# A change to a kernel

A Trainium2 kernel in raw Bass. Each change is traced through the code before it is run; then its result is given, and at the end why.

## The inputs

The reference program's inputs, by name, type and shape:

~~~text
x: float32 [6250, 128]
src: int32 [200000]
dst: int32 [200000]
edge_weight: float32 [200000]
L0_gnn_weight: float32 [3, 128, 128]
L0_gnn_w_ih: float32 [384, 128]
L0_gnn_w_hh: float32 [384, 128]
L0_gnn_b_ih: float32 [384]
L0_gnn_b_hh: float32 [384]
L1_gnn_W0: float32 [128, 128]
L1_gnn_b0: float32 [128]
L1_gnn_W1: float32 [128, 128]
L1_gnn_b1: float32 [128]
L1_gnn_W2: float32 [128, 128]
L1_gnn_b2: float32 [128]
~~~

## The kernel

This version passes the check below. Parts that the changes do not touch are left out, as marked.

~~~python
from contextlib import ExitStack
import concourse.bass as bass
from concourse import mybir
F32 = mybir.dt.float32
I32 = mybir.dt.int32
I16 = mybir.dt.int16
F16 = mybir.dt.float16
BF16 = mybir.dt.bfloat16
ALU = mybir.AluOpType
ACT = mybir.ActivationFunctionType
P = 128
N_NODES = 6250
N_EDGES = 200000
N_LAYERS = 3
# ... lines 15 to 22 left out
TILES = -(-N_NODES // P)
NODES = TILES * P
FULL = N_NODES // P
TAIL = N_NODES - FULL * P
GROUPS = 14
GW = NODES // GROUPS
SUB = GW // 4
PARTS = GW // SUB
STRIPS = NODES // SUB
WIDE = TILES + 1
ROW = TILES * SUB
SIZE = STRIPS * P * ROW
SLAB_TILES = [(0, 13), (13, 25), (25, 37), (37, 49)]
SLABS = len(SLAB_TILES)
SH = 13
RUN = 100
RUN_SPANS = 4
ROW_BUFS = 10
RUN_PAIRS = RUN_SPANS * 112
RUN_LENGTHS = [RUN, RUN, RUN, RUN // 2]
RUN_STARTS = [0, RUN, 2 * RUN, 3 * RUN]
RUNS = len(RUN_LENGTHS)
REST = RUN_PAIRS - (RUNS - 1) * P
assert 2 * REST == P
# ... lines 47 to 52 stand in the diff
SLOTS = P
SHARE = SLOTS // WIN
OWN = SHARE - 1
LANES = 112
GATHERS = NODES // WIN // LANES
# ... lines 58 to 63 left out
assert LAST_LEAP * LEAP + REACH == N_EDGES and REACH >= LEAP + SHARE
AHEAD_SPANS = 4
BATCH = 8
BUFS = 2
# ... lines 68 to 71 left out
SPAN = WIN * LANES
STRIP_BATCHES = SUB // WIN // BATCH
STRIPS_PER_GATHER = SPAN // SUB
BATCHES = STRIPS_PER_GATHER * STRIP_BATCHES
GATES_AT = 1
FIRST_BATCH = 1
PAIRS = GROUPS // 2
PT = TILES // PAIRS
# ... lines 80 to 82 left out
EB = 125
BLOCKS = N_EDGES // EB
CHUNK = 4
CHUNKS = [(c, min(CHUNK, TILES - c)) for c in range(0, TILES, CHUNK)]
NC = len(CHUNKS)
SECOND_BANKS = [1, 2, 3, 5] * 3 + [1]
THIRD_BANKS = [6, 7, 6, 7, 0, 6, 7, 0, 6, 7, 6, 7, 6]
def gnn_program(nc, x, src, dst, firsts, nodes, edges, edge_weight, gnn_w, w_ih, w_hh, b_ih, b_hh,
                W0, b0, W1, b1, W2, b2, out):
    ctx = ExitStack()
    with ctx:
        def sb(name, shape, dt=F32):
            return ctx.enter_context(nc.sbuf_tensor(name, shape, dt))
        def sem(name):
            return ctx.enter_context(nc.semaphore(name))
# ... lines 98 to 101 left out
        y_rows = nc.dram_tensor("y_rows", [P * TILES, P], F32).ap()
# ... lines 103 to 108 left out
        xT = sb("xT", [P, NODES])
# ... lines 110 to 113 left out
        Y = sb("Y", [P, TILES, P])
        ring_flat = sb("ring", [P, (WIN * STRIPS_PER_GATHER + 1) * ROW])[:, :]
        ident = sb("ident", [P, P])
# ... lines 117 to 124 left out
        gw = sb("gw", [P, N_LAYERS, P])
# ... lines 126 to 131 left out
        bcur = sb("bcur", [P, 1])
# ... lines 133 to 143 left out
        x_tops = sb("x_tops", [P, GROUPS])
# ... lines 145 to 147 left out
        scale = sb("scale", [P, 1], I32)
        unscale = sb("unscale", [P, 1], I32)
# ... lines 150 to 160 left out
        run_base = sb("run_base", [P, WIN, RUNS])
# ... lines 162 to 175 left out
        earlier = sb("earlier", [EB, EB])
# ... lines 177 to 192 left out
        w_r, same, both, junk = (fallback(i) for i in range(2, 6))
        tjunk = fallback(6, F32, STRIPS - 1)
        ps = ctx.enter_context(nc.psum_tensor("ps", [P, 8, 512], F32))
# ... lines 196 to 214 left out
        s_wtp = sem("s_wtp")
# ... lines 216 to 220 left out
        s_ye1 = sem("s_ye1")
# ... lines 222 to 247 left out
        s_mark = sem("s_mark")
        s_tops = sem("s_tops")
# ... lines 250 to 288 left out
        s_run = [sem(f"s_run{i}") for i in range(RUNS)]
        s_runs = sem("s_runs")
        s_list = [sem(f"s_list{i}") for i in range(RUNS)]
        s_mask = sem("s_mask")
        s_rows = sem("s_rows")
# ... lines 294 to 299 stand in the diff
        s_fgv = sem("s_fgv")
        s_fn = sem("s_fn")
        s_slab_h = [sem(f"s_slab_h{i}") for i in range(2 * HALVES)]
        s_used_h = sem("s_used_h")
        s_act = sem("s_act")
# ... lines 305 to 315 left out
        OWN_TILES = 4
# ... lines 317 to 325 left out
        START = 1
# ... lines 327 to 335 left out
        MASK_STEPS = WIN + 3
        def sc_base(l):
            return SC_FIRST + SC * (l - 1) if l else 0
        def y_base(l, per_first):
            return per_first + NC * (l - 1) if l else 0
# ... lines 341 to 344 left out
        counts_at = [SLABS // 2 * PARTS * SH * SUB, 0]
        counts_size = HALVES * PARTS * HH * SUB // 2
# ... lines 347 to 351 left out
        y_flat = Y[:, :, :].rearrange("p t f -> p (t f)")
# ... lines 353 to 366 left out
        run_at = [SLABS * PARTS * SH * SUB + sum(run_sizes[:i]) for i in range(5)]
        assert run_at[-1] <= (WIN * STRIPS_PER_GATHER + 1) * ROW
        run_rows, run_sums, run_edges, run_weights = (ring_flat[:, run_at[i]:run_at[i + 1]] for i in range(4))
        run_rows = run_rows.rearrange("p (b f) -> p b f", f=P)
        run_sums = run_sums.rearrange("p (s d f) -> p s d f", s=RUNS, d=WIN)
        run_edges = run_edges.rearrange("p (e k) -> p e k", k=3)
        run_weights = run_weights.rearrange("p (d e) -> p d e", d=WIN)
# ... lines 374 to 376 left out
        def run_cols(run):
            return slice(RUN_STARTS[run], RUN_STARTS[run] + RUN_LENGTHS[run])
# ... lines 379 to 383 left out
        def every_window(iota, width):
            return iota[:, :].rearrange("p (o x t) -> p o x t", o=1, t=2).to_broadcast([P, BATCH, width // 2, 2])
# ... lines 386 to 393 left out
        def sources_of(par):
            return edges_now[:, par, :, 0:1].rearrange("p e o -> p (e o)").bitcast(I32)
        def psum_unit(a):
            return ps[:, 2 * a:2 * a + 2, 0:2 * TILES * UNIT].rearrange("p d (k j h) -> p d k j h", k=2, j=UNIT)
        AGG_BANK, COLUMN_BANK, RZ_BANK, IH_BANK = 4, 5, 6, 7
        agg_span = aggS[0][:, 0:SPAN]
        def natural(v):
            return v.rearrange("p (q d j) -> p q j d", d=WIN, j=UNIT)
        def in_units(v):
# ... lines 403 to 410 stand in the diff
        def group(t, g):
            return t[:, bass.ds(g * GW, GW)]
        def tile_cols(t, n=1):
            return slice(t * P, (t + n) * P)
        block = ctx.enter_context(nc.Block())
        @block.sync
        def _(sp):
# ... lines 418 to 423 left out
            sp.dma_start(gw[:, :, :], gnn_w.rearrange("l i o -> i l o")).then_inc(s_in, 16)
            sp.wait_ge(s_wsrc, 2 * 16 * WIN)
            sp.wait_ge(s_pad, 1)
            sp.dma_start(Y[:, 0:FULL, :], x[0:FULL * P, :].rearrange("(t p) f -> p t f", p=P)).then_inc(s_xin, 16)
            sp.dma_start(Y[0:TAIL, FULL, :], x[FULL * P:N_NODES, :]).then_inc(s_xin, 16)
            def layer_streams(adj, first, layers):
                with sp.Fori(0, layers) as l:
                    with sp.Fori(0, GROUPS) as g:
                        n = (first + l) * GROUPS + g
                        for s, (h0, h1) in enumerate(SLAB_TILES):
                            sp.wait_ge(s_used, SLABS * n + s + 1)
                            sp.dma_start(slab(s)[:, :, 0:h1 - h0, :].rearrange("p u h c -> p u (h c)"),
                                         strips(adj)[:, bass.ds(PARTS * g, PARTS), h0 * SUB:h1 * SUB])\
                              .then_inc(s_slab[s], 16)
            def dense_slab(layer, g, s):
                h0, h1 = SLAB_TILES[s]
                sp.wait_ge(s_used, SLABS * (layer * DENSE + g) + s + 1)
# ... lines 441 to 451 left out
            def store_strips(i, weighted):
                for par in range(2):
                    for b in range(STRIPS_PER_GATHER):
# ... lines 455 to 462 left out
                        else:
                            sp.sem_inc(s_sw[STRIPS_PER_GATHER * par + b], 16)
# ... lines 465 to 468 left out
            def spans_done():
# ... lines 470 to 477 left out
                for buf in range(2):
                    sp.wait_ge(s_near[buf], 16 * ((GATHERS + 4 - buf) // 2))
# ... lines 480 to 484 left out
            with sp.If(fits):
# ... lines 486 to 494 left out
                for s in range(SLABS // 2, SLABS):
                    dense_slab(0, 0, s)
                dense_streams(0, 1)
                spans_done()
                sp.dma_start(resT, x_keep).then_inc(s_kept, 16)
# ... lines 500 to 506 stand in the diff
                for r in range(2):
                    for s in range(HALVES):
                        sp.wait_ge(s_used, SLABS * (N_LAYERS - 1) * DENSE + HALVES * r + s + 1)
                        stream_counts(0, 0, r, s)
                for use, (s, r) in enumerate((s, r) for s in range(HALVES) for r in range(2)):
# ... lines 512 to 523 stand in the diff
                        store_pair(i - 2)
                store_pair(PAIRS - 2)
                t0 = PT * (PAIRS - 1)
                for c, (k0, k1) in enumerate(OUT_CHUNKS):
                    full = min(t0 + k1, FULL) - t0
                    sp.wait_ge(s_norm1, START + t0 + k1)
# ... lines 530 to 532 left out
                sp.wait_ge(s_out, 16 * (PAIRS + 2))
            with sp.Else():
                spans_done()
                sp.wait_ge(s_fgv, START + GV * GATHERS)
                sp.dma_start(xT[:, :], x_keep).then_inc(s_kept, 16)
                sp.wait_ge(s_zfill, 1)
                for adj in (adj_w, adj_c):
                    for u in range(STRIPS):
                        sp.dma_start(adj[u * P * ROW:(u + 1) * P * ROW].rearrange("(p e) -> p e", p=P),
                                     ring_flat[:, 0:ROW]).then_inc(s_zero, 16)
                with sp.Fori(0, BLOCKS) as b:
                    edges = bass.ds(b * EB, EB)
# ... lines 545 to 563 left out
                sp.wait_ge(s_out, 16 * NC)
        @block.gpsimd
        def _(pool):
            pool.iota(bases[:, :, :], pattern=[[1, WIN], [SPAN, GATHERS + AHEAD_SPANS]], base=0, channel_multiplier=WIN,
                      allow_small_or_imprecise_dtypes=True).then_inc(s_bases, 1)
            pool.iota(run_base[:, :, :], pattern=[[1, WIN], [WIN * P, RUNS]], base=(GATHERS - RUN_SPANS) * SPAN,
                      channel_multiplier=WIN, allow_small_or_imprecise_dtypes=True).then_inc(s_rbase, 1)
# ... lines 571 to 574 left out
            pool.memset(ident[:, :], 0.0).then_inc(s_const, 1)
            pool.memset(earlier[:, :], 1.0).then_inc(s_const, 1)
            pool.wait_ge(s_const, 2)
            pool.affine_select(out=ident[:, :], in_=ident[:, :], compare_op=ALU.not_equal, fill=1.0,
                               base=0, pattern=[[-1, P]], channel_multiplier=1).then_inc(s_const, 1)
            pool.affine_select(out=earlier[:, :], in_=earlier[:, :], compare_op=ALU.is_gt, fill=0.0,
                               base=0, pattern=[[-1, EB]], channel_multiplier=1).then_inc(s_const, 1)
            pool.iota(thresholds[:, :], pattern=[[SUB, STRIPS - 1]], base=SUB, channel_multiplier=0,
                      allow_small_or_imprecise_dtypes=True).then_inc(s_const, 1)
            pool.iota(row_id[:, :], pattern=[[0, 1]], base=0, channel_multiplier=1,
                      allow_small_or_imprecise_dtypes=True).then_inc(s_const, 1)
# ... lines 586 to 671 left out
            def prepare_spans(i):
                for par in range(2):
# ... lines 674 to 676 left out
                    pool.sem_inc(s_mark_pool, 1)
                    add_own(t + 1, 1 - par)
                    take_places(t + 2, par)
                    if isinstance(t, int) and 0 <= t + 2 - (GATHERS - RUN_SPANS) < RUN_SPANS:
                        run = t + 2 - (GATHERS - RUN_SPANS)
                        pool.tensor_scalar(span_take[:, run:run + 1], take_now[:, 0:1], float(N_EDGES - RUN), None, ALU.min)\
                            .then_inc(s_start, 1)
                        pool.wait_ge(s_start, run + 1)
# ... lines 685 to 691 left out
                    for d, k in enumerate(FETCH_AT):
                        pool.wait_ge(s_bmm, UNITS * (BUFS + BATCHES * t + k))
                        pool.sem_inc(s_mark_pool, 1)
# ... lines 695 to 698 left out
                    pool.sem_inc(s_mark_pool, 1)
                    gather_near(1 - par)
            def deal_takes():
                whole = (RUNS - 1) * P
# ... lines 703 to 705 left out
                for half in range(2):
                    pool.dma_start(run_take[half * REST:(half + 1) * REST, RUNS - 1:RUNS],
                                   takes[whole:RUN_PAIRS].rearrange("(p o) -> p o", o=1)).then_inc(s_dealt, 16)
            def gather_runs():
                pool.wait_ge(s_dealt, 48)
                pool.tensor_scalar(run_take[REST:P, RUNS - 1:RUNS], run_take[REST:P, RUNS - 1:RUNS], float(RUN // 2), None, ALU.add)\
                    .then_inc(s_half, 1)
                pool.wait_ge(s_half, 1)
                for run in range(RUNS):
                    pool.indirect_dma_start(out=run_nodes[:, run_cols(run)], out_offset=None,
                                            in_=nodes.rearrange("(e o) -> e o", o=1),
                                            in_offset=bass.IndirectOffsetOnAxis(ap=run_take[:, run:run + 1], axis=0))\
                        .then_inc(s_run[run], 16)
            with pool.Fori(0, GATHERS // 2 - 3) as i:
# ... lines 720 to 723 left out
            for buf in range(2):
                pool.wait_ge(s_near[buf], 16 * ((GATHERS + 4 - buf) // 2))
            def fetch_rows(layer):
                pool.wait_ge(s_rows, 16 * (layer + 1))
                for i in range(ROUNDS):
                    if i >= ROW_BUFS:
                        pool.wait_ge(s_acc, WIN * (ROUNDS * layer + i - ROW_BUFS + 1))
                    elif layer:
                        pool.wait_ge(s_acc, WIN * ROUNDS * layer)
                    pool.indirect_dma_start(out=run_rows[:, i % ROW_BUFS, :], out_offset=None, in_=y_rows,
# ... lines 734 to 739 stand in the diff
                for b in range(STRIPS_PER_GATHER):
                    pool.wait_ge(s_sh[b], 16 * (1 + GATHERS))
                for run in range(RUNS):
                    pool.indirect_dma_start(out=run_edges[:, run_cols(run), :].bitcast(I32).rearrange("p e k -> p (e k)"),
                                            out_offset=None, in_=edges,
# ... lines 745 to 752 stand in the diff
                    pool.wait_ge(s_bv, START + BV * (b + 1))
                    pool.sem_inc(s_mark_pool, 1)
                    for adj, val, s in ((adj_w, w_sum, s_scw), (adj_c, count, s_scc)):
                        pool.indirect_dma_start(out=adj.rearrange("(e o) -> e o", o=1),
                                                out_offset=bass.IndirectOffsetOnAxis(ap=cell[:, 0:1], axis=0),
                                                in_=val[:, :], in_offset=None, compute_op=ALU.add).then_inc(s, 16)
                    pool.wait_ge(s_scw, 16 * (b + 1))
                    pool.wait_ge(s_scc, 16 * (b + 1))
                    pool.sem_inc(s_scattered, 1)
        @block.tensor
        def _(pe):
            pe.sem_inc(s_used, SLABS)
            pe.sem_inc(s_used_h, 2 * HALVES)
            pe.sem_inc(s_evac, FREE)
            pe.sem_inc(s_act, FREE)
            pe.sem_inc(s_gate, FREE)
            for s in (s_gv, s_rz, s_n, s_ye, s_ye1, s_bv, s_scattered, s_frz, s_fgv, s_fn, s_fev, s_fgate, s_norm0, s_norm1):
                pe.sem_inc(s, START)
            pe.sem_inc(s_bmm, UNITS * BUFS)
            pe.sem_inc(s_bev, EV * UNITS)
            for s in (*s_sw, *s_sh):
                pe.sem_inc(s, 16)
            pe.sem_inc(s_cent, AHEAD)
            pe.wait_ge(s_const, N_CONST)
            def node_major(layer, w):
                for j, (c, n) in enumerate(CHUNKS):
                    pe.wait_ge(s_ye, START + NC * layer + max(j - 1, 0))
                    for k in range(n):
                        to, xt = ps[:, 6 + j % 2, k * P:(k + 1) * P], xT[:, tile_cols(c + k)]
                        if w is None:
                            mm = pe.transpose(to, xt, ident[:, :])
                        else:
                            mm = pe.matmul(to, xt, w, start=True, stop=True)
                    mm.then_inc(s_yp, 1)
                pe.wait_ge(s_ye, START + NC * layer + NC)
                pe.sem_inc(s_mark_pe, 1)
            def node_chunks(layer, lo, hi, banks):
                for j in range(lo, hi):
                    c, n = CHUNKS[j]
                    users = [i for i in range(j) if banks[i] == banks[j]]
                    if users:
                        pe.wait_ge(s_ye, START + NC * (layer - 1) + users[-1] + 1)
                    if layer == 1:
                        pe.wait_ge(s_fgv, START + GV * min(((c + n) * P - 1) // SPAN + 1, GATHERS))
                    else:
                        pe.wait_ge(s_gv, START + GV * (((c + n) * P - 1) // GW + 1))
                    for k in range(n):
                        mm = pe.transpose(ps[:, banks[j], k * P:(k + 1) * P], xT[:, tile_cols(c + k)], ident[:, :])
                    mm.then_inc(s_yp, 1)
            def aggregate(n, bank, last=True, slabs=range(SLABS), chunks_of=None, chunks_in_bank=0,
                          skipped=0):
                pe.wait_ge(s_evac, n + 1)
                for s in slabs:
                    h0, h1 = SLAB_TILES[s]
                    pe.wait_ge(s_slab[s], 16 * (n - skipped + 1))
                    for h in range(h0, h1):
                        if chunks_of is not None and (h % CHUNK == 0 or h == h0):
                            pe.wait_ge(s_ye, START + NC * (chunks_of - 1) + max(h // CHUNK + 1, chunks_in_bank))
                        mm = pe.matmul(ps[:, bank, 0:GW], Y[:, h, :], slab(s)[:, :, h - h0, :],
                                       start=(h == 0), stop=(last and h == TILES - 1))
                    mm.then_inc(s_used, 1)
# ... lines 814 to 938 left out
            def flip_sums(p, banks):
# ... lines 940 to 946 left out
                else:
                    pe.wait_ge(s_ye1, START + 4 * PT)
                for bank, (k0, k1) in zip(banks, PAIR_CHUNKS):
                    for k in range(k0, k1):
                        mm = pe.transpose(ps[:, bank, (k - k0) * P:(k - k0 + 1) * P], xT[:, tile_cols(PT * p + k)],
                                          ident[:, :])
                mm.then_inc(s_flip0, 1)
            def first_messages(lo, hi):
                for c in range(lo, hi):
                    p, part = divmod(c, 2)
# ... lines 957 to 959 left out
                    if before:
                        q, earlier_part = divmod(before[-1], 2)
                        pe.wait_ge(s_ye1, START + PT * q + PAIR_CHUNKS[earlier_part][1])
                    elif bank < 2:
                        pe.wait_ge(s_evac, FREE + 2 * GROUPS + bank - 1)
                    elif bank >= 6:
                        pe.wait_ge(s_norm0, START + PT * (PAIRS - 2))
                    elif bank in (2, 3):
                        pe.wait_ge(s_rz, START + 2 * 2 * GROUPS)
                    elif bank in (4, 5):
                        pe.wait_ge(s_norm0, START + PT * (PAIRS - 1))
                    for k in range(k0, k1):
                        mm = pe.matmul(ps[:, bank, (k - k0) * P:(k - k0 + 1) * P], xT[:, tile_cols(PT * p + k)], wcur[:, :],
                                       start=True, stop=True)
                    mm.then_inc(s_yp1, 1)
            def messages(l):
                pe.wait_ge(s_norm0, START + TILES)
                for j, (c, n) in enumerate(CHUNKS):
                    if j >= 6:
                        pe.wait_ge(s_ye1, START + y_base(l, TILES) + j - 5)
                    pe.wait_ge(s_act, FREE + (l - 1) * GROUPS + ((c + n) * P - 1) // GW + 1)
                    for k in range(n):
                        mm = pe.matmul(ps[:, 2 + j % 6, k * P:(k + 1) * P], xT[:, tile_cols(c + k)],
                                       wT[:, 2 * N_LAYERS + l, :], start=True, stop=True)
                    mm.then_inc(s_yp1, 1)
                    if j == 1:
                        pe.wait_ge(s_sc, sc_base(l) + 3)
                        pe.matmul(ps[:, 0, 0:1], w_top[:, :].to_broadcast([P, P]), x_top[:, :], start=True, stop=True)\
                          .then_inc(s_bnd, 1)
# ... lines 989 to 995 stand in the diff
                            for c0, c1 in PAIR_CHUNKS:
                                if k == c0 or h == h0 and c0 < k < c1:
                                    pe.wait_ge(s_ye1, START + max(PT * p + c1, 3 * PT if par else 2 * PT + 4))
                        elif fresh and h % CHUNK == 0:
                            pe.wait_ge(s_ye1, START + y_base(l, TILES) + h // CHUNK + 1)
                        for part in (Y_high, Y_low):
                            mm = pe.matmul(ps[:, par, 0:GW], part[:, h, :], counts_slab(par, s)[:, :, h - h0, :],
                                           start=(h == 0 and part is Y_high), stop=(h == TILES - 1 and part is Y_low))
                    mm.then_inc(s_used_h, 1)
# ... lines 1005 to 1010 stand in the diff
                    pe.wait_ge(s_add1, 2 * p + c - 1)
                k0, k1 = OUT_CHUNKS[c]
                for k in range(k0, k1):
                    mm = pe.transpose(ps[:, 4 + c, (k - k0) * P:(k - k0 + 1) * P], xT[:, tile_cols(PT * p + k)], ident[:, :])
                mm.then_inc(s_flip1, 1)
            def count_layers():
                for l in range(N_LAYERS - 1):
                    if l:
                        messages(l)
                    else:
                        halves_of_group(0, 0, 0, (0,), fresh=True)
                        flip_sums(PAIRS - 1, (6, 7))
                        first_messages(10, 12)
                        halves_of_group(0, 0, 1, (0,), fresh=True)
                        first_messages(12, 14)
                        for par in range(2):
# ... lines 1027 to 1050 stand in the diff
                    mm = pe.transpose(ps[:, COLUMN_BANK, kind * LANES:(kind + 1) * LANES], stage(v),
                                      ident[0:LANES, 0:LANES])
                mm.then_inc(s_colp, 1)
            def build_unit(n, buf, a):
                pe.wait_ge(s_bev, EV * (UNITS * n + a + 1))
                for w in range(a * UNIT, (a + 1) * UNIT):
                    for part in range(WPARTS):
                        for d in range(WIN):
                            slots = slice(d * SHARE, (d + 1) * SHARE)
                            sums = psum_unit(a)[:, d, :, w % UNIT, :]
                            if part == 0:
                                rhs = hot[slots, buf, w, 0:2, 0:TILES]
                            else:
                                rhs = hot[slots, buf, w, 1 + part, 0:TILES]
                                sums = sums[:, 1, :]
                            mm = pe.matmul(sums, hot_lo[slots, buf, w, :], rhs,
                                           start=(part == 0), stop=(part == WPARTS - 1))
                mm.then_inc(s_bmm, 1)
            def add_tiles(slot, lo, hi):
                for h in range(lo, hi):
                    mm = pe.matmul(ps[:, AGG_BANK, 0:SPAN], Y[:, h, :],
                                   strip_w[:, bass.ds(slot, 1), :, h, :].rearrange("p o b c -> p (o b) c"),
                                   start=(h == 0), stop=(h == TILES - 1))
                    if h == TILES - 1:
                        mm.then_inc(s_fagg, 1)
            def fused_gates(n):
# ... lines 1077 to 1080 left out
                for c in range(2):
                    half = ps[:, RZ_BANK, c * SPAN:(c + 1) * SPAN]
# ... lines 1083 to 1086 left out
            def turn_inputs(j):
# ... lines 1088 to 1092 left out
                for h in range(c, c + n):
                    mm = pe.transpose(ps[:, 6 + j % 2, (h - c) * P:(h - c + 1) * P], Y[:, h, :], ident[:, :])
                mm.then_inc(s_setp, 1)
# ... lines 1096 to 1182 left out
        def _(act):
# ... lines 1184 to 1290 left out
            def last_gru_layer():
                n0 = GROUPS
                first = len([j for j, (c, n) in enumerate(CHUNKS) if (c + n) * P <= (GROUPS - 2) * GW])
# ... lines 1294 to 1330 left out
                deviate(PAIRS - 2)
                first_highs(10, 12)
                keep_norm(PAIRS - 2, (4, 5))
                deviate(PAIRS - 1)
                first_highs(12, 14)
                keep_norm(PAIRS - 1, (6, 7))
            def rectify(l, i, par):
                g = 2 * i + par
# ... lines 1339 to 1346 stand in the diff
                act.wait_ge(s_stat1, STAT1 * p + STAT1_AT[c] + 2 * (k1 - k0))
                act.activation(deviations[:, k0:k1], moments[:, k0:k1, 1:2].rearrange("p k o -> p (k o)"), ACT.Sqrt,
                               bias=eps_t[:, 0:1]).then_inc(s_std1, 1)
                act.wait_ge(s_stat1, STAT1 * p + STAT1_AT[c + 1])
                for k in range(k0, min(k1, k_end)):
                    act.activation(res_tile(PT * p + k), res_tile(PT * p + k), ACT.Identity, bias=shifts[:, k:k + 1],
                                   scale=scales[:, k:k + 1]).then_inc(s_norm1, 1)
            def count_layers():
# ... lines 1355 to 1360 stand in the diff
                                           ps[:, 2 + j % 6, 0:n * P].rearrange("p (t f) -> p t f", f=P), ACT.Copy,
                                           scale=scale[:, 0:1].bitcast(F32)).then_inc(s_yh, 1)
                    else:
# ... lines 1364 to 1372 stand in the diff
                with act.Fori(1, PAIRS - 1) as i:
                    rectify(l, i, 0)
                    for c in range(2):
                        finish(i - 1, c)
                    rectify(l, i, 1)
# ... lines 1378 to 1385 stand in the diff
                act.activation(transposed, ps[:, COLUMN_BANK, 0:ROWS * LANES].rearrange("p (k w) -> p k w", k=ROWS), ACT.Copy)\
                   .then_inc(s_cola, 1)
            def fused_evac(n):
                act.wait_ge(s_fagg, n + 1)
                act.wait_ge(s_fgate, START + n)
                act.activation(by_unit(agg_span), natural(ps[:, AGG_BANK, 0:SPAN]), ACT.Copy).then_inc(s_fev, 1)
            def fused_sigmoids(n):
                act.wait_ge(s_fgate, START + n + 1)
                act.wait_ge(s_fgv, START + GV * n)
                for c, to in enumerate((r_t, z_t)):
                    act.activation(to[:, 0:SPAN], ps[:, RZ_BANK, c * SPAN:(c + 1) * SPAN], ACT.Sigmoid,
                                   bias=brz[:, c:c + 1]).then_inc(s_frz, 1)
# ... lines 1398 to 1400 left out
            def evac_span(t, par, use, n_gates):
                for k in range(BATCHES):
                    if isinstance(t, int):
                        j = BATCHES * t + k - X_AT
                        if 0 <= j < NC:
                            c, n = CHUNKS[j]
                            act.wait_ge(s_setp, j + 1)
                            act.activation(xT[:, tile_cols(c, n)], ps[:, 6 + j % 2, 0:n * P], ACT.Copy).then_inc(s_xt, 1)
                        if j == NC:
                            act.wait_ge(s_xt, NC)
                            act.dma_start(x_keep, xT[:, :]).then_inc(s_keep, 16)
# ... lines 1412 to 1421 left out
                    b, part = divmod(k, STRIP_BATCHES)
# ... lines 1423 to 1434 left out
            act.wait_ge(s_wtp, 1)
# ... lines 1436 to 1491 left out
        def _(dve):
# ... lines 1493 to 1627 left out
            def first_lows(lo, hi):
                for c in range(lo, hi):
# ... lines 1630 to 1632 left out
                    for k in range(k0, k1):
                        t = PT * p + k
                        dve.scalar_tensor_tensor(out=Y_low[:, t, :], in0=ps[:, Y_BANKS[c], (k - k0) * P:(k - k0 + 1) * P],
                                                 scalar=scales[:, t:t + 1], in1=Y_high[:, t, :], op0=ALU.mult,
                                                 op1=ALU.subtract).then_inc(s_ye1, 1)
            def last_gru_layer():
# ... lines 1639 to 1668 left out
                statistics(PAIRS - 2, (4, 5))
                first_lows(10, 12)
                statistics(PAIRS - 1, (6, 7))
                first_lows(12, 14)
            def finish(p, c):
                k0, k1 = OUT_CHUNKS[c]
                n, t0, done = k1 - k0, PT * p + k0, STAT1 * p + STAT1_AT[c]
# ... lines 1676 to 1680 left out
                dve.sem_inc(s_mark_dve, 1)
                for k in range(k0, k1):
                    dve.bn_stats(halves[:, k, :], res_tile(PT * p + k)).then_inc(s_stat1, 1)
                dve.wait_ge(s_stat1, done + n)
                dve.sem_inc(s_mark_dve, 1)
                for k in range(k0, k1):
                    dve.bn_aggr(moments[:, k, :], halves[:, k, :]).then_inc(s_stat1, 1)
                dve.wait_ge(s_std1, 2 * p + c + 1)
                dve.reciprocal(scales[:, k0:k1], deviations[:, k0:k1]).then_inc(s_stat1, 1)
# ... lines 1690 to 1696 stand in the diff
                        sc_step(l, 2, dve.tensor_reduce(w_top[:, :], w_abs[:, :], mybir.AxisListType.X, ALU.max))
                        dve.wait_ge(s_act, FREE + l * GROUPS)
# ... lines 1699 to 1704 stand in the diff
                                                     in0=ps[:, 2 + j % 6, 0:n * P].rearrange("p (t f) -> p t f", f=P),
# ... lines 1706 to 1717 stand in the diff
                    finish(PAIRS - 1, c)
                dve.wait_ge(s_stat1, STAT1 * PAIRS)
                for k in range(LAST_ACT, PT):
                    t = PT * (PAIRS - 1) + k
                    dve.tensor_scalar(res_tile(t), res_tile(t), scales[:, k:k + 1], shifts[:, k:k + 1], ALU.mult, ALU.add)\
# ... lines 1723 to 1725 left out
            def count_leaps(g):
                if not isinstance(g, int) or g:
                    dve.wait_ge(s_index, INDEX_STEPS * g)
                    dve.wait_ge(s_leap, g)
                if not isinstance(g, int) or g >= 2:
                    dve.wait_ge(s_steps, WIN * g)
                dve.tensor_scalar(counted[:, :], firsts_s[:, :], bases[:, 0, bass.ds(g, 1)], 0.0, ALU.is_lt, ALU.add,
                                  accum_out=n_leaps[:, :]).then_inc(s_leap, 1)
            def count_steps(g, buf, use):
                dve.wait_ge(s_near[buf], 16 * (use + 1))
                if not isinstance(g, int) or g:
                    dve.wait_ge(s_take, g)
                dve.wait_ge(s_leap, max(g, 1) + 1 if isinstance(g, int) else g + 1)
                for d in range(WIN):
                    if not isinstance(g, int) or g or d:
                        dve.wait_ge(s_steps, WIN * g + d)
                    dve.tensor_scalar(counted[:, 0:REACH], near[:, buf, :], bases[:, d, bass.ds(g, 1)], 0.0, ALU.is_lt,
                                      ALU.add, accum_out=steps_in[:, d:d + 1]).then_inc(s_steps, 1)
            def make_keys(t, par):
                made = [OWN_TILES]
                def key_step(ins):
                    made[0] += 1
                    ins.then_inc(s_key, 1)
                    dve.wait_ge(s_key, KEY_STEPS * t + made[0])
# ... lines 1750 to 1767 left out
            def first_columns():
                made = [0]
                def col_step(ins):
                    made[0] += 1
                    ins.then_inc(s_colv, 1)
                    dve.wait_ge(s_colv, made[0])
# ... lines 1774 to 1969 left out
~~~

## The check

Each version is built for the chip and then run in the instruction-level simulator with its race detector on. The run must end, and the outputs must be finite and agree with the reference within bounds. A version can fail by a data race, a semaphore race, a deadlock, NaN or inf, wrong values, a read of memory that it has not written, or a refusal by the build. The simulator fills memory that was never written with NaN and refuses most reads of bytes that still belong to an earlier tile. The race detector takes semaphore waits and drains, with what follows from them, as order. Queue order serves between TensorE's matmuls and transposes, except in the row-tile case below; on another engine it does not order a compute instruction's write after an earlier compute instruction's read, whatever the distance. It also counts as data races, when nothing orders them, two engines on one PSUM bank and 32-partition quadrant, reads included; two matmuls from different row tiles of one tiling mode into one bank and quadrant; and two Pool instructions in which different Q7 cores both read or both write the same 16 partitions, the cores being counted from each operand's start partition. A wait on an engine's compute instruction covers its earlier compute instructions. Most reads of SBUF or PSUM bytes last written under another tensor's name are refused, padding included.

## Change 1, to the kernel above

~~~diff
--- before.py
+++ after.py
@@ -47,6 +47,17 @@
 ROUNDS = sum(RUN_LENGTHS)
 SLOT_FIRST, SLOT_NEXT = 30, 33
 HALF_TILES = [(0, 25), (25, 49)]
+COUNT_GROUPS = GROUPS - 1
+ROWS_FROM = COUNT_GROUPS * GW
+SPLIT = 4
+QUARTER = RUN // SPLIT
+PICK_LANES = P // SPLIT
+PICK_LENGTHS = [QUARTER, RUN_LENGTHS[2], RUN_LENGTHS[3]]
+PICK_STARTS = [0, QUARTER, QUARTER + RUN_LENGTHS[2]]
+PICKS = len(PICK_LENGTHS)
+PICK_ROUNDS = sum(PICK_LENGTHS)
+PICK_BUFS = 9
+KEPT_FIRST = 28
 HALVES = len(HALF_TILES)
 HH = 25
 WIN = 2
@@ -294,6 +305,12 @@
         s_row = [sem(f"s_row{b}") for b in range(ROW_BUFS)]
         s_acc = sem("s_acc")
         s_flipr = sem("s_flipr")
+        s_picks = sem("s_picks")
+        s_pickl = sem("s_pickl")
+        s_pmask = sem("s_pmask")
+        s_yrows = sem("s_yrows")
+        s_prow = [sem(f"s_prow{b}") for b in range(PICK_BUFS)]
+        s_flipc = sem("s_flipc")
         s_fev = sem("s_fev")
         s_fgate = sem("s_fgate")
         s_frz = sem("s_frz")
@@ -403,8 +420,35 @@
             return v.rearrange("p (q j d) -> p q d j", d=WIN, j=UNIT)
         def by_unit(v):
             return v.rearrange("p (q j d) -> p q j d", d=WIN, j=UNIT)
-        Y_high = y_flat[:, 0:NODES // 2].bitcast(F16).rearrange("p (t f) -> p t f", f=P)
-        Y_low = y_flat[:, NODES // 2:NODES].bitcast(F16).rearrange("p (t f) -> p t f", f=P)
+        Y_parts = y_flat.bitcast(F16).rearrange("p (t k f) -> p t k f", k=2, f=P)
+        Y_high, Y_low = Y_parts[:, :, 0, :], Y_parts[:, :, 1, :]
+        pick_sizes = [PICKS * WIN * 2 * P, PICK_BUFS * P]
+        pick_at = [counts_at[0] + counts_size, counts_at[0] + counts_size + pick_sizes[0]]
+        assert pick_at[1] + pick_sizes[1] <= run_at[2]
+        pick_sums = ring_flat[:, pick_at[0]:pick_at[1]].rearrange("p (s d f) -> p s d f", s=PICKS, d=WIN)
+        pick_rows = ring_flat[:, pick_at[1]:pick_at[1] + pick_sizes[1]].rearrange("p (b f) -> p b f", f=P)
+        pick_halves = ring_flat[:, pick_at[1]:pick_at[1] + pick_sizes[1]].bitcast(F16).rearrange("p (b f) -> p b f", f=2 * P)
+        spare = gw[:, :, :].rearrange("p l f -> p (l f)")
+        quarter_edges = spare[:, 0:3 * QUARTER].rearrange("p (e k) -> p e k", k=3)
+        quarter_masks = spare[:, 3 * QUARTER:5 * QUARTER].rearrange("p (d e) -> p d e", d=WIN)
+        quarter_base = spare[:, 5 * QUARTER:5 * QUARTER + WIN]
+        ident_h = spare[:, P:P + P // 2].bitcast(F16)
+        fold_halves = spare[:, 2 * P:2 * P + P // 2]
+        fold_quarters = spare[:, 2 * P + P // 2:2 * P + P // 2 + PICK_LANES]
+        select = [fold_quarters, ident[:, :], fold_halves]
+        def pick_base(l):
+            return ROUNDS * (N_LAYERS - 1) + PICK_ROUNDS * l
+        def pick_of(i):
+            k = [k for k in range(PICKS) if i >= PICK_STARTS[k]][-1]
+            return k, i - PICK_STARTS[k]
+        def pick_source(i):
+            k, r = pick_of(i)
+            return quarter_edges[:, r, 0:1] if k == 0 else run_edges[:, RUN_STARTS[k + 1] + r, 0:1]
+        def pick_mask(i, d):
+            k, r = pick_of(i)
+            if k == 0:
+                return quarter_masks[:, d, r:r + 1]
+            return run_weights[:, d, RUN_STARTS[k + 1] + r:RUN_STARTS[k + 1] + r + 1]
         out_buf = ring_flat[:, 0:NODES].rearrange("p (t f) -> p t f", f=P)
         def res_tile(t, n=1):
             return shared[:, bass.ds(t * P, n * P)]
@@ -500,7 +544,8 @@
                 dense_streams(1)
                 def stream_counts(l, i, r, s):
                     h0, h1 = HALF_TILES[s]
-                    sp.wait_ge(s_used_h, HALVES * (GROUPS * l + 2 * i + r) + s + 1)
+                    first = HALVES if l and isinstance(i, int) and i == r == 0 else 0
+                    sp.wait_ge(s_used_h, HALVES * (COUNT_GROUPS * l + 2 * i + r) + first + s + 1)
                     sp.dma_start(counts_slab(r, s)[:, :, 0:h1 - h0, :].rearrange("p u h c -> p u (h c)"),
                                  strips(adj_h)[:, bass.ds(2 * PARTS * i + PARTS * r, PARTS), h0 * SUB:h1 * SUB])\
                       .then_inc(s_slab_h[HALVES * r + s], 16)
@@ -512,12 +557,17 @@
                     sp.wait_ge(s_used_h, 2 * HALVES + use + 1)
                     stream_counts(0, 1, r, s)
                 for l in range(N_LAYERS - 1):
-                    with sp.Fori(2 if l == 0 else 0, PAIRS) as i:
+                    for r in range(2 if l else 0):
+                        for s in range(HALVES):
+                            stream_counts(l, 0, r, s)
+                    with sp.Fori(1 if l else 2, PAIRS - 1) as i:
                         for r in range(2):
                             for s in range(HALVES):
                                 stream_counts(l, i, r, s)
+                    for s in range(HALVES):
+                        stream_counts(l, PAIRS - 1, 0, s)
                 for i in range(PAIRS):
-                    for r in range(2):
+                    for r in range(2 if i < PAIRS - 1 else 1):
                         for s in range(HALVES):
                             stream_counts(N_LAYERS - 1, i, r, s)
                     if i >= 2:
@@ -734,6 +784,44 @@
                                             in_offset=bass.IndirectOffsetOnAxis(
                                                 ap=run_edges[:, i, 0:1].bitcast(I32), axis=0))\
                         .then_inc(s_row[i % ROW_BUFS], 16)
+            def prepare_picks():
+                made = [0]
+                def pick_step(ins):
+                    made[0] += 1
+                    ins.then_inc(s_picks, 1)
+                    pool.wait_ge(s_picks, made[0])
+                pool.wait_ge(s_wtp, 1)
+                whole = WIN * PICK_LANES
+                pick_step(pool.iota(quarter_base, pattern=[[1, WIN]], base=ROWS_FROM, channel_multiplier=WIN,
+                                    allow_small_or_imprecise_dtypes=True))
+                for q in range(1, SPLIT):
+                    lanes = slice(q * PICK_LANES, (q + 1) * PICK_LANES)
+                    pick_step(pool.tensor_scalar(quarter_base[lanes, :], quarter_base[lanes, :], float(-whole * q), None, ALU.add))
+                pick_step(pool.tensor_copy(ident_h, ident[:, :]))
+                pick_step(pool.tensor_tensor(fold_halves, ident[:, 0:P // 2], ident[:, P // 2:P], ALU.add))
+                pick_step(pool.tensor_tensor(fold_quarters, fold_halves[:, 0:PICK_LANES], fold_halves[:, PICK_LANES:P // 2],
+                                             ALU.add))
+                for q in range(SPLIT):
+                    pool.dma_start(quarter_edges[q * PICK_LANES:(q + 1) * PICK_LANES, :, :],
+                                   run_edges[P - PICK_LANES:P, RUN_STARTS[1] + q * QUARTER:RUN_STARTS[1] + (q + 1) * QUARTER, :])\
+                        .then_inc(s_pickl, 16)
+            def fetch_picks(l):
+                pool.wait_ge(s_acc, WIN * pick_base(l))
+                if l == 0:
+                    pool.wait_ge(s_flipr, 2 * (N_LAYERS - 1))
+                    pool.wait_ge(s_pickl, 16 * SPLIT)
+                rows = y_rows.rearrange("(p t) f -> p t f", t=TILES)
+                pool.wait_ge(s_ye1, START + (y_base(l, TILES) + KEPT_FIRST // CHUNK if l else KEPT_FIRST))
+                pool.dma_start(rows[:, 0:KEPT_FIRST, :], Y[:, 0:KEPT_FIRST, :]).then_inc(s_yrows, 16)
+                pool.wait_ge(s_ye1, START + (y_base(l, TILES) + NC if l else TILES))
+                pool.dma_start(rows[:, KEPT_FIRST:TILES, :], Y[:, KEPT_FIRST:TILES, :]).then_inc(s_yrows, 16)
+                pool.wait_ge(s_yrows, 32 * (l + 1))
+                for i in range(PICK_ROUNDS):
+                    if i >= PICK_BUFS:
+                        pool.wait_ge(s_acc, WIN * (pick_base(l) + i - PICK_BUFS + 1))
+                    pool.indirect_dma_start(out=pick_rows[:, i % PICK_BUFS, :], out_offset=None, in_=y_rows,
+                                            in_offset=bass.IndirectOffsetOnAxis(ap=pick_source(i).bitcast(I32), axis=0))\
+                        .then_inc(s_prow[i % PICK_BUFS], 16)
             pool.wait_ge(s_flag, 1)
             fits = pool.value_load(flag[0:1, 0:1], min_val=0, max_val=1)
             with pool.If(fits):
@@ -745,8 +833,11 @@
                                             in_offset=bass.IndirectOffsetOnAxis(ap=run_take[:, run:run + 1], axis=0))\
                         .then_inc(s_list[run], 16)
                 pool.wait_ge(s_mask, MASK_STEPS * RUNS)
-                for layer in range(N_LAYERS - 1):
-                    fetch_rows(layer)
+                fetch_rows(0)
+                prepare_picks()
+                fetch_rows(1)
+                for l in range(N_LAYERS):
+                    fetch_picks(l)
             with pool.Else():
                 pool.wait_ge(s_zero, 16 * 2 * STRIPS)
                 with pool.Fori(0, BLOCKS) as b:
@@ -989,7 +1080,7 @@
             def halves_of_group(l, i, par, parts, fresh=False):
                 for s in parts:
                     h0, h1 = HALF_TILES[s]
-                    pe.wait_ge(s_slab_h[HALVES * par + s], 16 * (PAIRS * l + i + 1))
+                    pe.wait_ge(s_slab_h[HALVES * par + s], 16 * ((PAIRS - par) * l + i + 1))
                     for h in range(h0, h1):
                         if fresh and l == 0:
                             p, k = divmod(h, PT)
@@ -1005,6 +1096,37 @@
             def count_group(l, i, par, fresh=False):
                 pe.wait_ge(s_act, l * GROUPS + 2 * i + par + 1)
                 halves_of_group(l, i, par, range(HALVES), fresh)
+            def own_terms(l):
+                pe.wait_ge(s_act, (l + 1) * GROUPS)
+                if l == 0:
+                    pe.wait_ge(s_picks, SPLIT + 3)
+                for t in range(ROWS_FROM // P, TILES):
+                    r0 = max(0, ROWS_FROM - t * P)
+                    w0, n = (t * P + r0 - ROWS_FROM) // WIN, (P - r0) // WIN
+                    for d in range(WIN):
+                        c = d * GW // WIN + w0
+                        for part in (Y_high, Y_low):
+                            pe.matmul(ps[:, 1, c:c + n], part[:, t, :],
+                                      ident_h.rearrange("p (w d) -> p d w", d=WIN)[:, d, r0 // WIN:P // WIN],
+                                      start=(part is Y_high), stop=False)
+            def flip_picks(l, lists):
+                for k in lists:
+                    pe.wait_ge(s_acc, WIN * (pick_base(l) + PICK_STARTS[k] + PICK_LENGTHS[k]))
+                    n, w0 = [(PICK_LANES, 0), (P, PICK_LANES), (P // 2, PICK_LANES + P)][k]
+                    for d in range(WIN):
+                        c = d * GW // WIN + w0
+                        for half in range(2):
+                            mm = pe.matmul(ps[:, 1, c:c + n], pick_sums[:, k, d, half * P:(half + 1) * P], select[k][:, 0:n],
+                                           start=False, stop=(half == 1))
+                    if k == PICKS - 1:
+                        mm.then_inc(s_flipc, 1)
+            def last_groups(l):
+                i = PAIRS - 1
+                pe.wait_ge(s_act, l * GROUPS + 2 * i + 1)
+                halves_of_group(l, i, 0, (0,))
+                own_terms(l)
+                flip_picks(l, range(2))
+                halves_of_group(l, i, 0, (1,))
             def flip_out(p, c):
                 pe.wait_ge(s_act, FREE + (N_LAYERS - 1) * GROUPS + (2 * p + 1 if p == PAIRS - 1 and c == 0 else 2 * p + 2))
                 if p:
@@ -1027,24 +1149,25 @@
                             halves_of_group(0, 0, par, (1,), fresh=True)
                     for par in range(2 if l else 0):
                         count_group(l, 0, par, fresh=(par == 0))
-                    with pe.Fori(1, PAIRS) as i:
+                    with pe.Fori(1, PAIRS - 1) as i:
                         for par in range(2):
                             count_group(l, i, par)
+                    last_groups(l)
+                    flip_picks(l, range(2, PICKS))
                 l = N_LAYERS - 1
                 messages(l)
-                for i in range(PAIRS):
+                for i in range(PAIRS - 1):
                     count_group(l, i, 0, fresh=(i == 0))
                     if i:
                         for c in range(2):
                             flip_out(i - 1, c)
-                    if i < PAIRS - 1:
-                        count_group(l, i, 1)
-                    else:
-                        pe.wait_ge(s_act, l * GROUPS + 2 * i + 2)
-                        halves_of_group(l, i, 1, (0,))
-                        flip_out(i, 0)
-                        halves_of_group(l, i, 1, (1,))
-                        flip_out(i, 1)
+                    count_group(l, i, 1)
+                last_groups(l)
+                for c in range(2):
+                    flip_out(PAIRS - 2, c)
+                flip_picks(l, range(2, PICKS))
+                for c in range(2):
+                    flip_out(PAIRS - 1, c)
             def slots_to_partitions(t):
                 pe.wait_ge(s_own, OWN_STEPS * (t + 1))
                 for kind, v in enumerate((key_now, lo_now, weights_now)):
@@ -1339,8 +1462,13 @@
                 if isinstance(i, int) and l == 0 and i == 0:
                     act.wait_ge(s_used_h, 2 * HALVES + HALVES + 1 + par)
                 else:
-                    act.wait_ge(s_used_h, HALVES * (l * GROUPS + g + 3))
+                    act.wait_ge(s_used_h, HALVES * (l * COUNT_GROUPS + g + 3))
                 act.activation(by_unit(group(xT, g)), natural(ps[:, par, 0:GW]), ACT.Relu, bias=bcur[:, 0:1],
+                               scale=unscale[:, 0:1].bitcast(F32)).then_inc(s_act, 1)
+            def rectify_rows(l):
+                act.wait_ge(s_flipc, l + 1)
+                act.activation(group(xT, GROUPS - 1).rearrange("p (w d) -> p d w", d=WIN),
+                               ps[:, 1, 0:GW].rearrange("p (d w) -> p d w", d=WIN), ACT.Relu, bias=bcur[:, 0:1],
                                scale=unscale[:, 0:1].bitcast(F32)).then_inc(s_act, 1)
             def finish(p, c, k_end=PT):
                 k0, k1 = OUT_CHUNKS[c]
@@ -1355,6 +1483,7 @@
                 for l in range(N_LAYERS):
                     if l:
                         act.wait_ge(s_sc, sc_base(l) + 6)
+                        act.wait_ge(s_yrows, 32 * l)
                         for j, (c, n) in enumerate(CHUNKS):
                             act.wait_ge(s_yp1, y_base(l, 2 * PAIRS) + j + 1)
                             act.activation(Y_high[:, c:c + n, :],
@@ -1364,9 +1493,11 @@
                         for par in range(2):
                             rectify(0, 0, par)
                     if l < N_LAYERS - 1:
-                        with act.Fori(0 if l else 1, PAIRS) as i:
+                        with act.Fori(0 if l else 1, PAIRS - 1) as i:
                             for par in range(2):
                                 rectify(l, i, par)
+                        rectify(l, PAIRS - 1, 0)
+                        rectify_rows(l)
                 l = N_LAYERS - 1
                 for par in range(2):
                     rectify(l, 0, par)
@@ -1378,8 +1509,8 @@
                 rectify(l, PAIRS - 1, 0)
                 for c in range(2):
                     finish(PAIRS - 2, c)
+                rectify_rows(l)
                 finish(PAIRS - 1, 0)
-                rectify(l, PAIRS - 1, 1)
                 finish(PAIRS - 1, 1, k_end=LAST_ACT)
             def take_columns(t):
                 act.wait_ge(s_colp, t + 1)
@@ -1690,7 +1821,36 @@
                 dve.wait_ge(s_stat1, done + 2 * n + 1)
                 dve.scalar_tensor_tensor(out=shifts[:, k0:k1], in0=moments[:, k0:k1, 0:1].rearrange("p k o -> p (k o)"),
                                          scalar=-1.0, in1=scales[:, k0:k1], op0=ALU.mult, op1=ALU.mult).then_inc(s_stat1, 1)
+            def mark_picks():
+                dve.wait_ge(s_pickl, 16 * SPLIT)
+                dve.wait_ge(s_picks, SPLIT)
+                dve.wait_ge(s_acc, WIN * pick_base(0))
+                for d in range(WIN):
+                    dve.tensor_scalar(quarter_masks[:, d, :], quarter_edges[:, :, 2].bitcast(I32), quarter_base[:, d:d + 1], None,
+                                      ALU.is_equal).then_inc(s_pmask, 1)
+                    for run in (2, 3):
+                        now = run_cols(run)
+                        dve.tensor_scalar(run_weights[:, d, now], run_edges[:, now, 2].bitcast(I32), run_base[:, d, run:run + 1],
+                                          None, ALU.is_equal).then_inc(s_pmask, 1)
+                dve.wait_ge(s_pmask, WIN * PICKS)
+            def add_picks(l, lo, hi):
+                for i in range(lo, hi):
+                    k, r = pick_of(i)
+                    buf, done = i % PICK_BUFS, WIN * (pick_base(l) + i)
+                    dve.wait_ge(s_prow[buf], 16 * (len(range(buf, PICK_ROUNDS, PICK_BUFS)) * l + i // PICK_BUFS + 1))
+                    if r == 0 and l:
+                        dve.wait_ge(s_flipc, l)
+                    for d in range(WIN):
+                        if r:
+                            dve.wait_ge(s_acc, done + d + 1 - WIN)
+                            add = dve.scalar_tensor_tensor(out=pick_sums[:, k, d, :], in0=pick_halves[:, buf, :],
+                                                           scalar=pick_mask(i, d), in1=pick_sums[:, k, d, :],
+                                                           op0=ALU.mult, op1=ALU.add)
+                        else:
+                            add = dve.tensor_scalar(pick_sums[:, k, d, :], pick_halves[:, buf, :], pick_mask(i, d), None, ALU.mult)
+                        add.then_inc(s_acc, 1)
             def count_layers():
+                mark_picks()
                 for l in range(N_LAYERS):
                     if l:
                         sc_step(l, 1, magnitudes(l))
@@ -1699,6 +1859,7 @@
                         dve.wait_ge(s_tops, l * GROUPS)
                         find_scale(l, 0, 3)
                         sc_step(l, 8, dve.tensor_copy(bcur[:, :], bg[:, l:l + 1]))
+                        dve.wait_ge(s_yrows, 32 * l)
                         for j, (c, n) in enumerate(CHUNKS):
                             dve.wait_ge(s_yh, y_base(l, TILES) + j + 1)
                             dve.scalar_tensor_tensor(out=Y_low[:, c:c + n, :],
@@ -1706,12 +1867,14 @@
                                                      scalar=scale[:, 0:1].bitcast(F32), in1=Y_high[:, c:c + n, :],
                                                      op0=ALU.mult, op1=ALU.subtract).then_inc(s_ye1, 1)
                     if l < N_LAYERS - 1:
-                        with dve.Fori(0, GROUPS) as g:
+                        for g in range(GROUPS):
                             dve.wait_ge(s_act, FREE + l * GROUPS + g + 1)
-                            dve.sem_inc(s_mark, 1)
-                            dve.tensor_reduce(x_tops[:, bass.ds(g, 1)], group(xT, g), mybir.AxisListType.X, ALU.max)\
-                               .then_inc(s_tops, 1)
-                with dve.Fori(0, PAIRS - 1) as p:
+                            dve.tensor_reduce(x_tops[:, g:g + 1], group(xT, g), mybir.AxisListType.X, ALU.max).then_inc(s_tops, 1)
+                            if g < GROUPS - 2:
+                                add_picks(l, *(PICK_ROUNDS * e // (GROUPS - 2) for e in (g, g + 1)))
+                l = N_LAYERS - 1
+                for p in range(PAIRS - 1):
+                    add_picks(l, *(PICK_ROUNDS * e // (PAIRS - 1) for e in (p, p + 1)))
                     for c in range(2):
                         finish(p, c)
                 for c in range(2):
~~~

### Trace

1. Hunks in order.
 - Constants: COUNT_GROUPS = 13, ROWS_FROM = 13·448 = 5824, QUARTER = 25, PICK_LANES = 32, PICK_LENGTHS = [25, 100, 50], PICK_ROUNDS = 175, PICK_BUFS = 9.
 - Semaphores: s_picks, s_pickl, s_pmask, s_yrows, s_prow[9], s_flipc.
 - Views: Y_high and Y_low interleave per tile; pick_sums and pick_rows lie in ring; gw is reused as `spare`.
 - SP: stream_counts and its loops run over 13 groups per layer.
 - Pool: prepare_picks, fetch_picks.
 - PE: own_terms, flip_picks, last_groups, all in bank 1 for group 13.
 - ACT: rectify count, rectify_rows, s_yrows wait.
 - DVE: mark_picks, add_picks, unrolled x_tops loop.

2. Ring space. counts_at[0] = 2·4·13·112 = 11648 and counts_size = 11200, so pick_at = [22848, 24384], ending at 25536. The built assert compares this with run_at[2]. pick_sums covers the tail of slab 1 and part of run_rows; pick_rows covers the rest of run_rows and run_sums. Can an old reader still be active? DVE waits `dve.wait_ge(s_acc, WIN * pick_base(0))` = 1400, which is every run addition, and Pool waits on that plus s_flipr 4 before fetching. Slab 1 is read by PE matmuls that precede the messages whose results lead to s_act. These overlaps are ordered.

3. gw reuse. Edges 0:75, masks 75:125, base 125:127, ident_h 128:192, folds 256:320 and 320:352, all within 384 floats and disjoint. The last reads of gw are in left-out lines; the printed guard is `pool.wait_ge(s_wtp, 1)`. Writers: each Pool step waits for the one before, 1+3+1+1+1 = 7 steps, and PE waits `SPLIT + 3` = 7. DVE waits s_pickl 64 and s_picks 4. Nothing here is read before it is written.

4. Lists. Run 1 starts at node 5632, so node 5824 is lane 96: 32 lanes, each with 100 edges, cut into four quarters of 25. quarter_base on lane 32q+p is 5824+64q+2p−64q, as needed. Run 2 gives 128 windows and run 3 gives 64. Column starts in group 13 are 0, 32 and 160 per d, with lengths 32, 128 and 64, so 224 = GW/2 is covered exactly. `select` sums four, one and two lane blocks, which fits. The row order of y_rows is written in left-out lines; the new store uses "(p t)", and nothing printed contradicts it.

5. SP counts. s_used_h starts at 4. For l=1, i=0, r=0 the previous user is group 12 of layer 0: 4+2·12+s+1 = 29+s. The code gives 2·13+2+s+1 = 29+s. For r=1 it gives 29+s where 27+s suffices, and PE reaches 29+s without that load. For i=1, r=0, l=1: 2·15+s+1 = 31+s, which is group 13 in global count, slab s. s_slab_h waits 16·(7l+i+1) for par 0 and 16·(6l+i+1) for par 1, matching 7 and 6 loads a layer. ACT's 2·(13l+g+3) equals 4+26l+2(g+1). All agree.

6. DVE and Pool rounds. Round 0 of layer 0 waits s_prow[0] ≥ 16, and Pool round 9 waits s_acc ≥ 1402, which round 0 supplies. Buffer 0 has 20 uses per layer (0, 9, …, 171), matching len(range(0,175,9)). A first write in layer 1 waits s_flipc ≥ 1, set by PE after the last read. y_rows is rewritten only after s_acc shows every gather consumed, and Y only after s_yrows 32·l. No race turns up here.

7. Is there a cycle in the last layer? DVE finishes rounds at p=5 before finish(5). PE's last_groups needs those rounds; DVE reaches them after finish(4), whose flip_out(4) precedes last_groups in PE order. flip_out(5) follows last_groups and needs s_act 2+28+12, which ACT has given. rectify_rows comes after finish(5), and flip_picks(2) needs only s_acc. No cycle.

8. PSUM bank 1 in own_terms. It waits `s_act, (l + 1) * GROUPS`, so with FREE = 2 group 11 has been evacuated and the bank is free. The loop runs t = 45…48 and d = 0, 1. First trip: t=45, r0=64, w0=0, n=32, c=0, so columns 0:32; Y_high with start=True, then Y_low with start=False adds. Second trip: d=1, c=224, columns 224:256, again `start=(part is Y_high)`. What does this second start do to columns 0:32? The Trainium skill's PSUM page states that a first_mm matmul clears the written bits of the whole 2 KiB bank in the quadrants it touches, leaving the data. Bank 1 is one such region and the output spans all 128 partitions, so the bits of 0:32 are clear from here on.

9. Following the bits on: t=46 gives w0=32, n=64, columns 32:96 and 256:320; t=47 gives 96:160 and 320:384; t=48 gives 160:224 and 384:448. Every trip starts anew. After the last, only 384:448 has its bits set; 0:384 holds its sums with bits clear.

10. Does a later matmul depend on those bits? flip_picks uses `start=False, stop=(half == 1)`. For k=0, d=0, half=0, columns 0:32 have clear bits, so the product overwrites the own term and sets the bits; half=1 then adds. For k=1, d=0, columns 32:160 are overwritten the same way, and so are 224:256 and 256:384 for d=1, and 160:224 for k=2. Only 384:448 (k=2, d=1) accumulates on the own term. The matmuls between them, halves_of_group(…, 0, …), go to bank 0 and change nothing in bank 1.

11. Could this be harmless? The own term is each node's own message Y[node], brought in through ident_h. The picks add only rows of listed edges where the dst equals the window's node. So 384 of 448 columns of group 13 lose that message, in all three layers. rectify_rows reads bank 1 and writes xT, from which the outputs of the last tiles come. The result stays finite, and no ordering rule is broken, since all these matmuls are on one engine. Contrast build_unit: each region there finishes its parts before the next start in that bank, so the passing code never meets this.

12. Remaining legality. fp16 stationary with fp16 moving, then fp32 with fp32, both into fp32 PSUM, each output at most 128 columns in one bank. Pool operands are in SBUF. rectify_rows writes 448 columns of SBUF from one bank. The fourteen added semaphores cannot be summed against the 256 on the core, of which some are reserved, because declarations are left out.

13. Weighing. Waits, buffers and counts close; the hidden gw and y_rows lines are the residual unknowns. The repeated start in bank 1 drops the own terms on every schedule. The forecast is finite but wrong values, with some doubt over how finely the simulator applies the bit clearing.

Verdict before the run: it gives wrong values (chance of passing: 20 in 100).

### Result

The version failed with a data race.

~~~text
RaceCondition: Serialization hazard (Pool instruction with Q7 core 2 reading SBUF partitions 32-47 then Pool instruction with Q7 core 0 reading SBUF partitions 32-47): the earlier instruction completes at semaphore $216 >= 560 and engine Pool has only waited for $216 >= 544 when the current instruction issues; two Q7 cores both reading, or both writing, the same 16 SBUF partitions at the same time can corrupt data and hang the Pool engine (seen on trn2 hardware). Make the Pool engine wait for the earlier instruction's completion before it issues the current one.
Earlier instruction:
I-2876 :  PL DMACopy out=[dt.float32@ring_set+23296:[[27440, 128], [1, 128]]] in=[dt.float32@y_rows_set:[[128, 6272], [1, 128]], dt.int32@ring_set+26620:[[27440, 128], [1, 1]], R[Pool_last_index_2874]] queue=qPoolDynamic mode=Copy oob_is_err=True cce_op=AluOpType.bypass single_packet=False ant_dge_precooked=False  update:S[s_row0]+=16
Current instruction:
I-2916 :  PL TensorScalarPtr wait:S[s_picks]>=1 out=[dt.float32@gw_set+12413:[[384, 32], [1, 2]]] in=[dt.float32@gw_set+12413:[[384, 32], [1, 2]], -64] op0=AluOpType.add reverse0=False op1=AluOpType.bypass reverse1=False apply_transpose=False is_tensor_scalar_addr=False is_scalar_tensor_tensor=False is_tensor_tensor_scan=False negate_second_output=False  update:S[s_picks]++1
~~~

## Trying a fix

I-2876 is round 340 of `fetch_rows(0)`: all 128 index lanes, core 2 on partitions 32-47, completing at `s_row0` 560. Pool's last wait there, `s_acc` 2·(349−10+1) = 680, covers rounds to 339, hence 544. `prepare_picks`, newly called between the fetches, then issues I-2916 on lanes 32:64; counted from partition 32, core 0 reads 32-47. Its `s_picks` wait orders only the iota. All ten last gathers need covering; `s_acc` 700 does so through DVE's row waits, and `fetch_rows(1)` needs it anyway. The other two offset steps follow the same wait.

Separately, steps 8 to 10 hold: each repeated start in `own_terms` clears bank 1's bits, so `flip_picks` overwrites own terms. Only the first matmul there may start.

~~~diff
--- before.py
+++ after.py
@@ -792,4 +792,5 @@
                     pool.wait_ge(s_picks, made[0])
                 pool.wait_ge(s_wtp, 1)
+                pool.wait_ge(s_acc, WIN * ROUNDS)
                 whole = WIN * PICK_LANES
                 pick_step(pool.iota(quarter_base, pattern=[[1, WIN]], base=ROWS_FROM, channel_multiplier=WIN,
@@ -1109,5 +1110,5 @@
                             pe.matmul(ps[:, 1, c:c + n], part[:, t, :],
                                       ident_h.rearrange("p (w d) -> p d w", d=WIN)[:, d, r0 // WIN:P // WIN],
-                                      start=(part is Y_high), stop=False)
+                                      start=(t == ROWS_FROM // P and d == 0 and part is Y_high), stop=False)
             def flip_picks(l, lists):
                 for k in lists:
~~~

The 700th addition comes after every layer 0 gather and needs nothing from `prepare_picks`, so the wait closes the hazard without a cycle. The single start clears the bank's bits over all quadrants; each fresh column is then overwritten once and afterwards accumulated. The likely remaining risks are a race over `gw` or `ring` whose other users are left out, the row order of `y_rows`, or a further fault that the early stop hid. That leaves the odds near even. Chance of passing: 57 in 100.

The patched version stopped with an error in the simulator.

~~~text
RuntimeError: I-11421: start=False matmul into ps outside an open accumulation group in that PSUM bank (none started, already stopped, or the data belongs to another group): missing start=True?
~~~

### A second try, on top of the first

The serialization hazard no longer shows; the PSUM half of the first try fell short. The message does not name the line of I-11421. Two printed places fit it. With only the first own matmul starting, columns 0:32, the next goes to 224:256 with `start=False`; if groups are followed by column, nothing opened those columns and they hold group 11's data. And `flip_picks` stops at each `half == 1`, so if groups are followed by bank, the k=0, d=1 product comes after a stop. Restoring the many starts would bring back the bit clearing. The repair opens one group over all 448 columns and stops it once. A matmul of `ident` with a zero column, broadcast to `GW`, starts it; all own and pick products then accumulate, and only the last carries stop. The zero column needs one more Pool step, hence `SPLIT + 4`.

~~~diff
--- before.py
+++ after.py
@@ -436,4 +436,6 @@
         fold_halves = spare[:, 2 * P:2 * P + P // 2]
         fold_quarters = spare[:, 2 * P + P // 2:2 * P + P // 2 + PICK_LANES]
+        zero_at = 2 * P + P // 2 + PICK_LANES
+        zero_column = spare[:, zero_at:zero_at + 1]
         select = [fold_quarters, ident[:, :], fold_halves]
         def pick_base(l):
@@ -803,4 +805,5 @@
                 pick_step(pool.tensor_tensor(fold_quarters, fold_halves[:, 0:PICK_LANES], fold_halves[:, PICK_LANES:P // 2],
                                              ALU.add))
+                pick_step(pool.memset(zero_column, 0.0))
                 for q in range(SPLIT):
                     pool.dma_start(quarter_edges[q * PICK_LANES:(q + 1) * PICK_LANES, :, :],
@@ -1101,5 +1104,6 @@
                 pe.wait_ge(s_act, (l + 1) * GROUPS)
                 if l == 0:
-                    pe.wait_ge(s_picks, SPLIT + 3)
+                    pe.wait_ge(s_picks, SPLIT + 4)
+                pe.matmul(ps[:, 1, 0:GW], ident[:, :], zero_column.to_broadcast([P, GW]), start=True, stop=False)
                 for t in range(ROWS_FROM // P, TILES):
                     r0 = max(0, ROWS_FROM - t * P)
@@ -1110,5 +1114,5 @@
                             pe.matmul(ps[:, 1, c:c + n], part[:, t, :],
                                       ident_h.rearrange("p (w d) -> p d w", d=WIN)[:, d, r0 // WIN:P // WIN],
-                                      start=(t == ROWS_FROM // P and d == 0 and part is Y_high), stop=False)
+                                      start=False, stop=False)
             def flip_picks(l, lists):
                 for k in lists:
@@ -1119,5 +1123,5 @@
                         for half in range(2):
                             mm = pe.matmul(ps[:, 1, c:c + n], pick_sums[:, k, d, half * P:(half + 1) * P], select[k][:, 0:n],
-                                           start=False, stop=(half == 1))
+                                           start=False, stop=(k == PICKS - 1 and d == WIN - 1 and half == 1))
                     if k == PICKS - 1:
                         mm.then_inc(s_flipc, 1)
~~~

The zero product writes every column of the group, sets its bits and adds nothing, so own terms and picks sum correctly under either way of following groups. The eight Pool steps match PE's wait, and DVE's wait for four is unchanged. Column 352 of `spare` lies outside every other view. The risks are the broadcast as a moving operand, a read of columns whose own last product carries no stop, and values or races that the earlier stops hid. Chance of passing: 66 in 100.

The patched version passed the check.

The run confirms that no reported fault remains; the patched version was not run on a chip. Both hazards are cured. `WIN * ROUNDS` orders Pool behind the last ten gathers, a wait that `fetch_rows(1)` needs later anyway; it gives up their overlap with `prepare_picks`. The zero product and the single stop ran together, so neither is proven necessary alone. On the bit rule, one start already serves columns not yet written, so the zero product is likely spare. That `s_acc` 700 covers the last ten gathers rests on DVE's row waits, which stand in left-out lines; the passing run bears it out. The second try was loose in one place: after the first own matmul the next is the `Y_low` product, again into columns 0:32, and only the third goes to 224:256.

## Why change 1 failed

The deciding rule comes from the check and the message: Q7 cores count from an operand's start partition, so equal partitions can belong to two cores. In the passing kernel `fetch_rows(1)` followed directly, and its gathers also start at partition 0, so each core kept its partitions.

The hazard is real on trn2, so a chip is exposed to corruption or a hang. Whether these two accesses would overlap in time is not run; the addition also follows a completed iota.

The second fault has at least two rules. A start clears the written bits of the whole bank in the quadrants that it writes, as step 8 says. The simulator further wants each `start=False` matmul here inside a group still open in its bank, so this group needs one stop, at its end. On the chip the stop flag has no observable effect, as the PSUM page of the Trainium skill states.

The trace in hindsight. No step set the Pool operands' start partitions against the Q7 cores. Step 12 said of them only "Pool operands are in SBUF", and on Pool's side step 3 followed only the s_wtp guard and the s_picks order inside `prepare_picks`, without asking which Pool gathers were still open. Step 13's "Waits, buffers and counts close" is therefore false. The check's text states the core rule, so the page sufficed.

Steps 8 to 11 found a second, likely fault, the repeated `start=(part is Y_high)` in one bank. It was not run alone, and the patched version lacks it. Step 10 quoted `stop=(half == 1)` but no step asked whether later products still fell in an open group. The first try's run ended on that group rule, so an error by the simulator, rather than wrong values, was a likely end for this part as well.

Step 2 said `pick_rows` covers the rest of `run_rows` and `run_sums`; it ends at 25536, and `run_sums` ends at 25600. Step 1 put all of `last_groups` in bank 1, but its `halves_of_group(l, i, 0, ...)` calls are group 12 in bank 0, as step 10 says. Step 7 said that `last_groups` needs the rounds of p=5; it calls `flip_picks(l, range(2))`, which needs rounds 0 to 124, and DVE has these by the end of the p=4 call (rounds 116 to 144), before finish(4). Only `flip_picks(l, range(2, PICKS))` needs the rounds of p=5, so the finding of no cycle stands.

To carry over. When a Pool instruction follows another whose operand starts at a different partition, and different Q7 cores would both read or both write the same 16 partitions, check that Pool has waited for the earlier one's completion; after gathers, a ring-buffer wait leaves the last buffers' worth open. When sums in several column ranges of one PSUM bank and quadrant are still open together, let only the first matmul start and only the last stop. Ranges that are each finished before the next start in that bank may each have their own start and stop, as in `build_unit`.
